# A change to a kernel

A Trainium2 kernel in raw Bass. Each change is traced through the code before it is run; then its result is given, and at the end why.

## The inputs

From the reference program:

~~~python
kernel_name = 'mk_decoder_preln_d2_seqx_r4_db0a2b'
~~~

The reference program's inputs, by name, type and shape:

~~~text
x: float32 [16, 112, 256]
ctx_1024: float32 [16, 375, 256]
mask_Bx1xSxS2_if1: int32 [16, 1, 112, 375]
mask_Bx1xSxS2_bk0: bool [16, 1, 112, 375]
L0_attn_qkv_w: float32 [3072, 256]
L0_attn_z_w: float32 [1024, 256]
L0_attn_b_w: float32 [8, 256]
L0_attn_a_w: float32 [8, 256]
L0_attn_conv_w: float32 [3072, 1, 4]
L0_attn_dt_bias: float32 [8]
L0_attn_A_log: float32 [8]
L0_attn_norm_w: float32 [128]
L0_attn_out_w: float32 [256, 1024]
L0_xattn_Wv: float32 [256, 256]
L0_xattn_Wk: float32 [256, 256]
L0_xattn_Wq: float32 [256, 256]
L0_xattn_Wo: float32 [256, 256]
L0_xattn_bo: float32 [256]
L0_ffn_gate_w: float32 [8, 256]
L0_ffn_gate_b: float32 [8]
L0_ffn_expert_w: float32 [8, 256, 256]
L0_ffn_expert_b: float32 [8, 256]
L1_attn_Wq: float32 [256, 256]
L1_attn_Wk: float32 [256, 256]
L1_attn_Wv: float32 [256, 256]
L1_xattn_Wq: float32 [256, 256]
L1_xattn_bq: float32 [256]
L1_xattn_Wk: float32 [256, 256]
L1_xattn_bk: float32 [256]
L1_xattn_Wv: float32 [256, 256]
L1_xattn_bv: float32 [256]
L1_xattn_Wo: float32 [256, 256]
L1_xattn_bo: float32 [256]
L1_ffn_w1_w: float32 [1024, 256]
L1_ffn_w1_s: float32 [1024]
L1_ffn_w2_w: float32 [1024, 256]
L1_ffn_w2_s: float32 [1024]
L1_ffn_h1_w: float32 [1024, 1024]
L1_ffn_h1_s: float32 [1024]
L1_ffn_h2_w: float32 [1024, 1024]
L1_ffn_h2_s: float32 [1024]
L1_ffn_w3_w: float32 [256, 1024]
L1_ffn_w3_s: float32 [256]
~~~

## The kernel

This version passes the check below. Parts that the changes do not touch are left out, as marked.

~~~python
from contextlib import ExitStack
import numpy as np
import concourse.bass as bass
from concourse import mybir
F32 = mybir.dt.float32
BF16 = mybir.dt.bfloat16
I32 = mybir.dt.int32
U8 = mybir.dt.uint8
ACT = mybir.ActivationFunctionType
ALU = mybir.AluOpType
AXX = mybir.AxisListType.X
B, T, D = 16, 112, 256
S2 = 375
KD = D // 128
G = 4
GT = G * T
NG = B // G
HEADS, DK = 8, 128
# ... lines 19 to 32 left out
NEAR, MID, FAR = PAIR, 2 * PAIR, 3 * PAIR
AHEAD = 8
RINGS = 9
UNITS = HEADS * NG
LN_GDN, LN_MOE, LN_ATTN, LN_FFN = 0, 4, 8, 12
SIGNALS = """
const kq_w0 kq_w1 vz_w0 vz_w1 w_gdn w_x0 w_moe w_attn w_x1 w_ffn x_in0 x_in1 x_in2 x_in3 c_ident c_ba c_gdn setup_dve setup_act setup_pool out_done hidden_w0 hidden_w1
# ... lines 40 to 46 stand in the diff
logits route ex gateT_ps gateT bias bias_x expert moe_x
fold qk q_sb v_ps v_sb A_S A_soft A_P A_PT_ps A_PT A_PV attn_x
w12 silu h0 h12 combined mixed gelu y_ps y ffn_x
"""
def nth(unit, per, n=0):
    return unit * per + n + 1
# ... lines 53 to 58 left out
def two(ap):
    return ap.rearrange("p (g d) -> p g d", g=2)
def heads_of(ap):
    return ap.rearrange("p (h t) -> p h t", h=XH)
def memory(nc, ctx):
    k = Box()
    def sb(name, shape, dt=F32):
        return ctx.enter_context(nc.sbuf_tensor(name, shape, dt))
    k.x = sb("x", [T, B, D])
    k.ident = sb("ident", [128, 128])
    k.before = sb("before", [T, T])
# ... lines 70 to 80 left out
    k.norm_w = sb("norm_w", [128, 1])
    k.gdn_out_w = sb("gdn_out_w", [128, HEADS, D])
    k.xw = [{n: sb(f"x{n}{l}", [128, KD, D]) for n in ("q", "k", "v", "o")} for l in range(2)]
    k.xb_row = [sb(f"xo_bias{l}", [128, D]) for l in range(2)]
# ... lines 85 to 94 left out
    k.expert_w = sb("expert_w", [128, KD, EXPERTS * D])
    k.expert_b = sb("expert_b", [EXPERTS, D])
    k.attn_w = sb("attn_w", [128, KD, 3 * D])
    k.w12 = sb("w12", [128, 2, KD, HID])
    k.hw = [sb(f"h{n}_w", [128, HT, HID]) for n in (1, 2)]
    k.w3 = sb("w3", [128, HT, D])
    k.hid_s = sb("hid_s", [128, 4, HT])
    k.w3_s = sb("w3_s", [T, D])
    k.stats = sb("stats", [T, G, 6])
    k.mean_var = sb("mean_var", [T, G, 2])
    k.var_eps = sb("var_eps", [T, G])
    k.rstd = sb("rstd", [T, G])
    k.xn = sb("xn", [T, G, D])
# ... lines 108 to 110 left out
    k.silu = sb("silu", [128, 2, GT])
    k.small = sb("small", [T, 16, G * EXPERTS])
    k.soft = sb("soft", [128, G, T])
    mixed = sb("mixed", [128, GT])
    k.soft_max = sb("soft_max", [T, 4, G])
    k.ps = ctx.enter_context(nc.psum_tensor("ps", [128, 8, 512], F32))
    late = k.hw[1][:, :, :].rearrange("p a b -> p (a b)")
    late1 = k.hw[0][:, :, :].rearrange("p a b -> p (a b)")
# ... lines 119 to 125 stand in the diff
    k.gamma = k.big_a[0:T, 1, :]
    k.fade_i = p3(k.big_a[0:T, 5, :])
    k.gam_s, k.gam_i = p3(k.big_a[0:T, 2, :]), p3(k.big_a[0:T, 3, :])
    k.qT, k.kT = ([k.big_b[:, n, :] for n in pair] for pair in ((0, 6), (1, 4)))
    k.vT, k.zT = (k.big_b[:, n, :] for n in (2, 3))
    k.oT = k.big_b[:, 4, :]
    k.sz = [k.big_b[:, 5, :], k.big_b[:, 6, :]]
    k.M = [four(w) for w in (k.big_a[0:T, 4, 0:G * FAR], spare[:, 2 * G * DK:2 * G * DK + G * FAR])]
    k.R = [p3(k.big_a[0:T, 6, :]), p3(k.big_b[0:T, 7, :])]
    at = 2 * G * DK + G * FAR
    k.A, k.A_less = four(spare[:, at:at + G * MID]), four(spare[:, at + G * MID:at + G * FAR])
# ... lines 137 to 179 left out
    k.c_xn = k.xn[:, 2, :]
    k.oa = k.big_b[:, 0, :]
    k.on = k.big_b[0:T, 1, 0:D]
# ... lines 183 to 190 left out
    silu = k.silu[:, :, :].rearrange("p a b -> p (a b)")
# ... lines 192 to 207 left out
def ln_dve_stats(dve, k, s, n, first):
    if n:
        dve.wait_ge(s["xn"], n)
    for j in range(G):
        ins = dve.bn_stats(k.stats[:, j, :], k.x[:, first + j, :])
# ... lines 213 to 215 left out
        ins = dve.bn_aggr(k.mean_var[:, j, :], k.stats[:, j, :])
    ins.then_inc(s["ln"], 1)
    dve.wait_ge(s["ln"], nth(n, 3, 1))
    dve.tensor_scalar(k.var_eps[:, :], k.mean_var[:, :, 1], 1e-5, None, ALU.add).then_inc(s["ln"], 1)
def ln_dve_scale(dve, k, s, n, first):
    dve.wait_ge(s["ln_rstd"], n + 1)
    for j in range(G):
        ins = dve.tensor_scalar(k.xn[:, j, :], k.x[:, first + j, :], k.mean_var[:, j, 0:1], k.rstd[:, j:j + 1],
                                ALU.subtract, ALU.mult)
    ins.then_inc(s["xn"], 1)
def ln_pool(pool, k, s, n):
    pool.wait_ge(s["ln"], nth(n, 3, 2))
    pool.tensor_tensor(k.rstd[:, :], k.var_eps[:, :], k.minus_half[:, :], ALU.pow).then_inc(s["ln_rstd"], 1)
# ... lines 229 to 231 left out
def ln_pe_half(pe, k, s, n, c, bank):
    pe.wait_ge(s["xn"], n + 1)
    for j in range(G):
        ins = pe.transpose(k.ps[:, bank, j * T:(j + 1) * T], k.xn[:, j, c * 128:(c + 1) * 128], k.ident[0:T, 0:T])
    ins.then_inc(s["lnT"], 1)
def ln_copy(eng, k, s, n, c, bank, dst, done):
    eng.wait_ge(s["lnT"], nth(n, KD, c))
    if done == "lnT_act":
        eng.activation(dst, k.ps[:, bank, 0:GT], ACT.Copy).then_inc(s[done], 1)
# ... lines 241 to 243 left out
def start_tiles(k):
# ... lines 245 to 249 left out
    rstd = flat[:, 4 * n + 3 * B:4 * n + 4 * B]
# ... lines 251 to 259 left out
def start_dve_stats(dve, k, s, g):
    gates, mean_var, var, rstd, stats = start_tiles(k)
    dve.wait_ge(s[f"x_in{g}"], 16)
    for q in range(G * g, G * g + G):
        ins = dve.bn_stats(stats[:, q, :], k.x[:, q, :])
# ... lines 265 to 267 left out
        ins = dve.bn_aggr(mean_var[:, q, :], stats[:, q, :])
# ... lines 269 to 271 left out
    dve.tensor_scalar(var[:, at], mean_var[:, at, 1], 1e-5, None, ALU.add).then_inc(s["ln"], 1)
def start_dve_scale(dve, k, s, g):
    gates, mean_var, var, rstd, stats = start_tiles(k)
# ... lines 275 to 279 left out
        ins = dve.tensor_scalar(start_xn(k, g)[:, j, :], k.x[:, q, :], mean_var[:, q, 0:1], rstd[:, q:q + 1],
                                ALU.subtract, ALU.mult)
    ins.then_inc(s["xn"], 1)
# ... lines 283 to 291 left out
        ins = dve.tensor_copy(bb[:, b, at, :], ba[:, :, 0:HEADS])
    ins.then_inc(s["ba_in"], 1)
def start_dve_gate_out(dve, k, s, b):
# ... lines 295 to 298 left out
    dve.tensor_scalar(bb[:, b], bb[:, b], 1.0, None, ALU.add).then_inc(s["gates"], 1)
# ... lines 300 to 304 left out
    dve.scalar_tensor_tensor(k.gate_rows[:, 1, :, at], t2[:, b].rearrange("p s h -> p h s"), -1.0,
                             k.decay[:, :].unsqueeze(2).to_broadcast([T, HEADS, BATCH]), ALU.mult, ALU.mult).then_inc(s["gates"], 1)
def start_pool_root(pool, k, s, g):
    gates, mean_var, var, rstd, stats = start_tiles(k)
    at = slice(G * g, G * g + G)
    pool.wait_ge(s["ln"], nth(g, 3, 2))
    pool.tensor_tensor(rstd[:, at], var[:, at], k.minus_half[:, :], ALU.pow).then_inc(s["ln_rstd"], 1)
def start_pe_turn(pe, k, s, g):
    pe.wait_ge(s["xn"], g + 1)
# ... lines 314 to 327 left out
        ins = pe.matmul(k.ps[0:16, gate_bank(g), 0:GT], k.ba_w[:, c, :], k.gdn_xT[:, g, c, :], start=(c == 0), stop=(c == KD - 1))
# ... lines 329 to 332 left out
        ins = pe.transpose(k.ps[0:T, gate_bank(g), GT + j * 16:GT + (j + 1) * 16], k.gate_cols[g % 2][:, PER_SEQ[j]], k.ident[0:16, 0:16])
    ins.then_inc(s["ba_t"], 1)
def start_act_copy(act, k, s, g):
    for c, done in enumerate(("lnT_act", "lnT_dve")):
        act.wait_ge(s["lnT"], nth(g, KD, c))
        act.activation(k.gdn_xT[:, g, c, :], k.ps[:, turn_banks(g)[c], 0:GT], ACT.Copy).then_inc(s[done], 1)
def start_act_gates(act, k, s, g):
# ... lines 340 to 342 left out
    act.activation(k.gate_cols[g % 2], k.ps[0:16, gate_bank(g), 0:GT], ACT.Copy).then_inc(s["ba_sb"], 1)
def start_act_soft_plus(act, k, s, b):
# ... lines 345 to 348 left out
    act.activation(t1[:, b], t1[:, b], ACT.Exp, scale=-1.0).then_inc(s["soft_plus"], 1)
    act.activation(bb[:, b], bb[:, b], ACT.Exp, scale=-1.0).then_inc(s["soft_plus"], 1)
    act.wait_ge(s["soft_plus"], nth(b, 4, 1))
    act.activation(t1[:, b], t1[:, b], ACT.Ln, bias=1.0).then_inc(s["soft_plus"], 1)
PER_SEQ = [slice(j * T, (j + 1) * T) for j in range(G)]
# ... lines 354 to 360 left out
def is_late(u):
    return u >= UNITS - AHEAD
def gate_z_bank(f):
    return 2 if is_late(f - 1) else 4
def out_banks(u):
    return (7, 6) if u == UNITS - 1 else (0, 4)
# ... lines 367 to 371 left out
def invert_row(dve, k, s, h, t):
    first = (2 * (BLOCK - 1) + 1) * h + 2 * (t - 1)
    if t == 1:
        dve.wait_ge(s["ni_in"], 32 * (h + 1))
        if h:
            dve.wait_ge(s["td_w"], 32 * h)
    if first:
        dve.wait_ge(s["tri"], first)
# ... lines 380 to 382 left out
    dve.tensor_tensor(tmp, NI.unsqueeze(1).to_broadcast([128, t, t]), TI[:, 0:t, 0:t], ALU.mult).then_inc(s["tri"], 1)
    dve.wait_ge(s["tri"], first + 1)
    dve.tensor_reduce(TI[:, 0:t, t], tmp, AXX, ALU.add).then_inc(s["tri"], 1)
def rows_first(dve, k, s, h):
    dve.wait_ge(s["tri"], (2 * (BLOCK - 1) + 1) * (h + 1) - 1)
    dve.tensor_copy(k.TIn.rearrange("p (t c) -> p t c", t=BLOCK),
                    k.TI.rearrange("p (c t) -> p t c", c=BLOCK)).then_inc(s["tri"], 1)
def join(eng, k, s, h, part):
# ... lines 391 to 394 left out
    def product(rows, cols):
        eng.tensor_tensor(tmp, halves(rows).unsqueeze(2).to_broadcast([128, HALF, BLOCK, BLOCK]),
                          cols.rearrange("p (a b) -> p a b", a=BLOCK).unsqueeze(1).to_broadcast([128, HALF, BLOCK, BLOCK]),
                          ALU.mult).then_inc(s["pair"], 1)
    if part == 0:
        eng.wait_ge(s["c_in"], 32 * (h + 1))
        eng.wait_ge(s["pair_in"], 64 * (h + 1))
        if h:
            eng.wait_ge(s["pair"], first)
        product(k.B_half, k.C_full)
    elif part == 1:
        eng.wait_ge(s["pair"], first + 1)
        eng.tensor_reduce(halves(k.Z_half), tmp, AXX, ALU.add).then_inc(s["pair"], 1)
    elif part == 2:
        eng.wait_ge(s["pair"], first + 2)
        product(k.Z_half, k.A_full)
    else:
        eng.wait_ge(s["pair"], first + 3)
        if h:
            eng.wait_ge(s["off_w"], 32 * h)
        eng.tensor_reduce(halves(k.E_half), tmp, AXX, ALU.add).then_inc(s["pair"], 1)
def gdn_pe(pe, k, s):
    ps = k.ps
    def project(w, c_in, bank, done):
        for c in range(KD):
            ins = pe.matmul(ps[:, bank, 0:GT], w[:, c, :], c_in[:, c, :], start=(c == 0), stop=(c == KD - 1))
        ins.then_inc(s[done], 1)
    def keys(a, slot):
# ... lines 423 to 425 left out
        earlier = a if a >= AHEAD else a - 1
# ... lines 427 to 437 left out
        elif slot == 4:
            pe.wait_ge(s["conv_kq"], nth(a, 6, 2))
            for c in PER_SEQ:
                ins = pe.matmul(ps[0:T, k_bank, c], kT[:, c], kT[:, c], start=True, stop=True)
            ins.then_inc(s["kk"], 1)
        elif slot == 3:
            pe.wait_ge(s["cum"], a + 1)
            if a:
                pe.wait_ge(s["gamma"], a)
# ... lines 447 to 453 stand in the diff
        elif slot == 10:
            pe.wait_ge(s["conv_kq"], nth(a, 6, 5))
            for c in PER_SEQ:
                ins = pe.matmul(ps[0:T, q_bank, c], kT[:, c], qT[:, c], start=True, stop=True)
            ins.then_inc(s["kq"], 1)
    def values(f, slot):
        h, g = f // NG, f % NG
        if slot == 6:
            pe.wait_ge(s[f"vz_w{h % 2}"], 16 * (h // 2 + 1))
            if f:
                pe.wait_ge(s["W0"], f)
# ... lines 465 to 467 left out
        elif slot == 8:
            if is_late(f - 1):
                pe.wait_ge(s["N0"], UNITS)
                pe.wait_ge(s["sz"], f)
            elif f >= 2:
                pe.wait_ge(s["gdn_x"], f - 1)
            project(k.vz_w[h % 2][:, Z_], k.gdn_xT[:, g], gate_z_bank(f), "proj_vz")
        elif slot == 13:
            pe.wait_ge(s["conv_v"], nth(f, 3, 2))
            for j, c in enumerate(PER_SEQ):
                ins = pe.transpose(ps[0:T, 3, j * DK:(j + 1) * DK], k.vT[:, c], k.ident[:, :])
            ins.then_inc(s["vtok"], 1)
    def solve(u, part):
        h, g = u // NG, u % NG
        M, R = k.M[u % 2], k.R[u % 2]
        if part == "M":
            pe.wait_ge(s["N0"], u + 1)
            pe.wait_ge(s[f"dn_in{h % 2}"], 192 * (h // 2 + 1))
            if is_late(u):
                pe.wait_ge(s["QG"], UNITS)
                pe.wait_ge(s["M"], u)
            elif u:
                pe.wait_ge(s["R_sum"], u)
            for j, c in enumerate(PER_SEQ):
                ins = pe.matmul(ps[0:T, matrix_bank(u), j * FAR:(j + 1) * FAR], k.N0[u % RINGS][:, c],
                                k.Dn[h % 2][:, g * G + j, 0:FAR], start=True, stop=True)
            ins.then_inc(s["M_ps"], 1)
        elif part == "R":
            pe.wait_ge(s["QG"], max(u + 1, AHEAD))
            if u:
                pe.wait_ge(s["R"], u)
            for j, c in enumerate(PER_SEQ):
                ins = pe.matmul(ps[0:T, 7, c], k.Dn[h % 2][:, g * G + j, :], k.QG[u % RINGS][:, c], start=True, stop=True)
            ins.then_inc(s["R_ps"], 1)
        elif part == "Y1":
            pe.wait_ge(s["M"], u + 1)
            pe.wait_ge(s["R"], u + 1)
            for j in range(G):
                ins = pe.matmul(ps[0:FAR, 5, j * FAR:(j + 1) * FAR], M[:, j, :], R[:, j, NEAR:], start=(j == 0), stop=True,
                                skip_group_check=True)
            ins.then_inc(s["Y1"], 1)
        elif part == "Y2":
            pe.wait_ge(s["A"], u + 1)
            for j in range(G):
                ins = pe.matmul(ps[0:MID, 5, j * FAR + NEAR:(j + 1) * FAR], M[0:FAR, j, 0:MID], k.A[0:FAR, j, :],
                                start=False, stop=True, skip_group_check=True)
            ins.then_inc(s["Y2"], 1)
        elif part == "Y3":
            pe.wait_ge(s["less"], u + 1)
            for j in range(G):
                ins = pe.matmul(ps[0:NEAR, 5, j * FAR + MID:(j + 1) * FAR], M[0:FAR, j, 0:NEAR], k.A_less[0:FAR, j, :],
                                start=False, stop=True, skip_group_check=True)
            ins.then_inc(s["Y3"], 1)
    def out_of(u):
        pe.wait_ge(s["R_sum"], u + 1)
# ... lines 523 to 544 stand in the diff
                ins = pe.matmul(ps[0:T, out_banks(u)[j // 2], (j % 2) * D:(j % 2 + 1) * D], k.oT[:, j * T:(j + 1) * T],
                                k.gdn_out_w[:, u // NG, :], start=True, stop=True)
                if u == UNITS - 1 and j == 1:
# ... lines 548 to 553 stand in the diff
    keys(0, 0)
    start_pe_turn(pe, k, s, 2)
    start_pe_gates(pe, k, s, 1)
    keys(0, 2)
    start_pe_tokens(pe, k, s, 0)
    start_pe_tokens(pe, k, s, 1)
# ... lines 560 to 576 left out
    for a in range(3, AHEAD + 1):
        for slot in (4, 0, 3, 10, 2):
            if slot in (4, 10):
                keys(a - 1, slot)
            elif a < AHEAD:
# ... lines 582 to 584 left out
            values(0, 8)
    values(0, 13)
    solve(0, "M")
    solve(0, "R")
    for u in range(UNITS - AHEAD):
        a = u + AHEAD
# ... lines 591 to 598 stand in the diff
            tail(u - 1, 4)
        solve(u, "Y3")
        keys(a, 4)
        values(u + 1, 6)
# ... lines 603 to 608 stand in the diff
    for u in range(UNITS - AHEAD, UNITS):
        more = is_unit(u + 1)
        solve(u, "Y1")
        if more:
            values(u + 1, 6)
# ... lines 614 to 620 stand in the diff
            solve(u + 1, "M")
        solve(u, "Y3")
        tail(u - 1, 4)
        if more:
            solve(u + 1, "R")
        out_of(u)
        if more:
# ... lines 628 to 638 stand in the diff
        h = a // NG
        k_bank, q_bank = key_banks(a)
        kT, qT = key_tiles(k, a)
        if slot == 0:
            act.wait_ge(s["proj_kq"], 2 * a + 1)
            act.activation(kT, ps[:, k_bank, 0:GT], ACT.Copy, scale=k.taps[:, h, 1, TAPS - 1:TAPS]).then_inc(s["tap_kq"], 1)
        elif slot == 2:
            act.wait_ge(s["proj_kq"], 2 * a + 2)
            act.activation(qT, ps[:, q_bank, 0:GT], ACT.Copy, scale=k.taps[:, h, 0, TAPS - 1:TAPS]).then_inc(s["tap_kq"], 1)
# ... lines 648 to 652 left out
    def values(f, slot):
        h = f // NG
        if slot == 6:
            act.wait_ge(s["proj_vz"], 2 * f + 1)
            act.activation(k.vT, ps[:, 3, 0:GT], ACT.Copy, scale=k.taps[:, h, 2, TAPS - 1:TAPS]).then_inc(s["tap_v"], 1)
        elif slot == 8:
            act.wait_ge(s["proj_vz"], 2 * f + 2)
            act.activation(k.zT, ps[:, gate_z_bank(f), 0:GT], ACT.Tanh, scale=0.5).then_inc(s["tanh"], 1)
        elif slot == 13:
            act.wait_ge(s["vtok"], f + 1)
            if f >= 2:
                act.wait_ge(s["O"], f - 1)
            act.activation(k.W0[f % 2], ps[0:T, 3, 0:G * DK], ACT.Copy).then_inc(s["W0"], 1)
    def solve(u, part):
        if part == "R":
            act.wait_ge(s["R_ps"], u + 1)
            if u >= 2:
                act.wait_ge(s["O"], u - 1)
            act.activation(k.R[u % 2], p3(ps[0:T, 7, 0:GT]), ACT.Copy).then_inc(s["R"], 1)
        elif part == "A":
            act.wait_ge(s["Y1"], u + 1)
            if u:
                act.wait_ge(s["less"], u)
# ... lines 676 to 690 stand in the diff
    act.activation(k.decay[:, :], k.decay[:, :], ACT.Exp).then_inc(s["setup_act"], 1)
    start_act_copy(act, k, s, 0)
    start_act_gates(act, k, s, 0)
    start_act_copy(act, k, s, 1)
    act.wait_ge(s["c_gdn"], 112)
    keys(0, 0)
# ... lines 697 to 702 left out
    act.wait_ge(s["setup_pool"], 1)
# ... lines 704 to 714 left out
    for a in range(3, AHEAD):
        for slot in (0, 3, 2):
            keys(a, slot)
        if a == NG + 1:
            values(0, 6)
            values(0, 8)
    values(0, 13)
# ... lines 722 to 729 stand in the diff
        keys(a, 3)
# ... lines 731 to 741 stand in the diff
            values(u + 1, 8)
            solve(u + 1, "R")
            squares(u)
            values(u + 1, 13)
# ... lines 746 to 752 stand in the diff
    ps = k.ps
    def other_taps(h, n, bank, dst, tapped, done, at):
        dve.wait_ge(s[tapped[0]], tapped[1])
        for i in range(1, TAPS):
            dve.scalar_tensor_tensor(p3(dst)[:, :, i:], p3(ps[:, bank, 0:GT])[:, :, 0:T - i],
                                     k.taps[:, h, n, TAPS - 1 - i:TAPS - i], p3(dst)[:, :, i:], ALU.mult, ALU.add).then_inc(s[done], 1)
            if i < TAPS - 1:
                dve.wait_ge(s[done], at + i)
    def keys(a, slot):
# ... lines 762 to 768 left out
        elif slot == 4:
            dve.wait_ge(s["kk"], a + 1)
            dve.wait_ge(s["gam"], nth(a, 4, 2))
            if a >= RINGS:
                dve.wait_ge(s["M_ps"], a - RINGS + 1)
                old = (a - RINGS) // NG
                dve.wait_ge(s[f"nd_w{old % 2}"], 256 * (old // 2 + 1))
            dve.tensor_tensor(p3(k.N0[a % RINGS]), p3(ps[0:T, k_bank, 0:GT]), k.gam_s, ALU.mult).then_inc(s["N0"], 1)
        elif slot == 10:
            dve.wait_ge(s["kq"], a + 1)
            dve.wait_ge(s["gam"], nth(a, 4, 3))
            if a >= RINGS:
                dve.wait_ge(s["R_ps"], a - RINGS + 1)
            dve.tensor_tensor(p3(k.QG[a % RINGS]), p3(ps[0:T, q_bank, 0:GT]), k.gam_i, ALU.mult).then_inc(s["QG"], 1)
    def values(f, slot):
# ... lines 784 to 786 left out
        elif slot == 9:
            dve.wait_ge(s["tanh"], f + 1)
            if is_late(f - 1):
                dve.wait_ge(s["gated"], f - 1)
            dve.scalar_tensor_tensor(k.sz[f % 2], k.zT, 1.0, ps[:, gate_z_bank(f), 0:GT], ALU.add, ALU.mult).then_inc(s["sz"], 1)
    def solve(u, part):
        y_ps = four(ps[0:FAR, 5, 0:G * FAR])
        if part == "M":
            dve.wait_ge(s["M_ps"], u + 1)
            if u >= 2:
                dve.wait_ge(s["Y3"], u - 1)
            dve.tensor_tensor(k.M[u % 2], four(ps[0:T, matrix_bank(u), 0:G * FAR]),
                              k.off_blocks[:, 0:FAR].unsqueeze(1).to_broadcast([T, G, FAR]), ALU.mult).then_inc(s["M"], 1)
        elif part == "less":
            dve.wait_ge(s["Y2"], u + 1)
            if u:
                dve.wait_ge(s["Y3"], u)
            dve.tensor_tensor(k.A_less[0:FAR], y_ps[:, :, MID:], k.A[0:FAR, :, NEAR:], ALU.subtract).then_inc(s["less"], 1)
        elif part == "R":
            dve.wait_ge(s["Y3"], u + 1)
            R = k.R[u % 2][0:FAR, :, NEAR:]
            dve.tensor_tensor(R, R, y_ps, ALU.add).then_inc(s["R_sum"], 1)
# ... lines 809 to 825 stand in the diff
            invert_row(dve, k, s, h, t)
    start_dve_stats(dve, k, s, 0)
    for g in range(1, NG):
        start_dve_stats(dve, k, s, g)
        start_dve_scale(dve, k, s, g - 1)
    start_dve_scale(dve, k, s, NG - 1)
# ... lines 832 to 836 left out
    for a in range(1, AHEAD + 1):
        for slot in (2, 4, 3, 10):
# ... lines 839 to 852 left out
            elif a < AHEAD:
                keys(a, slot)
        if a == 2:
            dve.tensor_scalar(k.norm_w[:, :], k.norm_w[:, :], 0.5, None, ALU.mult).then_inc(s["setup_dve"], 1)
    values(0, 9)
    solve(0, "M")
    for u in range(UNITS - AHEAD):
        a = u + AHEAD
# ... lines 861 to 864 left out
        if u:
            tail(u - 1, 3)
        solve(u, "less")
        keys(a, 3)
        if u:
            tail(u - 1, 5)
        solve(u, "R")
# ... lines 872 to 884 left out
        solve(u + 1, "M")
# ... lines 886 to 889 left out
    for u in range(UNITS - AHEAD, UNITS):
# ... lines 891 to 899 left out
        tail(u - 1, 3)
        solve(u, "less")
        if more:
            values(u + 1, 7)
            values(u + 1, 9)
            solve(u + 1, "M")
        else:
            cross_head_dve(dve, k, s, 0, 0)
        solve(u, "R")
# ... lines 909 to 912 left out
        tail(u - 1, 5)
    cross_head_dve(dve, k, s, 0, 1)
    for slot in (3, 5):
        if slot == 5:
            mask_rows(dve, k, s, 0)
        tail(UNITS - 1, slot)
def gdn_pool(pool, k, s):
    def sums(a):
# ... lines 921 to 925 left out
        pool.tensor_tensor(k.soft[0:T, :, :], k.before[:, :].unsqueeze(1).to_broadcast([T, G, T]),
                           k.beta_decay[:, 1, h, g, :].unsqueeze(2).to_broadcast([T, G, T]), ALU.mult).then_inc(s["cum"], 1)
    def fades(a):
# ... lines 929 to 934 left out
        for tile, mask in ((k.fade_s, k.minus_strict), (k.fade_i, k.upto)):
            pool.tensor_tensor(tile, mask[:, :].unsqueeze(1).to_broadcast([T, G, T]), beta, ALU.mult).then_inc(s["gam"], 1)
    def gammas(a):
        pool.wait_ge(s["gamma"], a + 1)
        pool.wait_ge(s["gam"], nth(a, 4, 1))
        if a:
            pool.wait_ge(s["N0"], a)
            pool.wait_ge(s["QG"], a)
# ... lines 943 to 951 stand in the diff
    pool.wait_ge(s["xn"], NG)
    for tile in k.Dn:
        pool.memset(tile, 0.0).then_inc(s["zeros"], 1)
    pool.wait_ge(s["c_gdn"], 112)
    sums(0)
    fades(0)
# ... lines 958 to 964 left out
    for a in range(2, AHEAD):
        gammas(a)
        if a + 2 <= AHEAD:
# ... lines 968 to 971 left out
    for u in range(UNITS - AHEAD):
        h2 = head_due(u, 2)
        if u:
            sums(u + AHEAD)
        if h2 is not None:
            join(pool, k, s, h2, 0)
        gammas(u + AHEAD)
        if h2 is not None:
            join(pool, k, s, h2, 2)
        if is_unit(u + AHEAD + 1):
            fades(u + AHEAD + 1)
        root(u)
    for u in range(UNITS - AHEAD, UNITS):
        h3, h2 = head_due(u, 3), head_due(u, 2)
        if u > UNITS - AHEAD:
# ... lines 987 to 992 left out
    root(UNITS - 1)
def gdn_sp(sp, k, s, a):
    def diagonal(unit):
        h, g = unit // NG, unit % NG
        if unit % NG == 0 and h >= 2:
            sp.wait_ge(s["ni_in"], 32 * (h - 1))
            sp.wait_ge(s["c_in"], 32 * (h - 1))
# ... lines 1000 to 1011 left out
    def gather(h):
        sp.wait_ge(s[f"nd_w{h % 2}"], 256 * (h // 2 + 1))
        if h:
            sp.wait_ge(s["tri"], (2 * (BLOCK - 1) + 1) * h)
            sp.wait_ge(s["pair"], 4 * h)
        for e, at in enumerate((FIRST, SECOND)):
            sp.dma_start(square(half(k.NI, e)), pairs(k.nd[h % 2, :, :, at, at])).then_inc(s["ni_in"], 16)
        for e in range(2):
            sp.dma_start(square(half(k.C_full, e)), pairs(k.nd[h % 2, :, :, FIRST, SECOND])).then_inc(s["c_in"], 16)
    def exchange(h):
        sp.wait_ge(s["tri"], (2 * (BLOCK - 1) + 1) * (h + 1))
        if h >= 2:
            sp.wait_ge(s[f"dn_in{h % 2}"], 192 * (h // 2))
        for dram, tile in ((k.td, k.TI), (k.tn, k.TIn)):
            sp.dma_start(dram[h % 2].rearrange("e s p a b -> (e s p) (a b)"), tile).then_inc(s["td_w"], 16)
        sp.wait_ge(s["td_w"], 32 * (h + 1))
        if h:
            sp.wait_ge(s["pair"], 4 * h)
        for e in range(2):
            sp.dma_start(square(half(k.B_half, e)), pairs(k.tn[h % 2, 1, :, :, e * HALF:(e + 1) * HALF])).then_inc(s["pair_in"], 16)
            sp.dma_start(square(half(k.A_full, e)), pairs(k.td[h % 2, 0])).then_inc(s["pair_in"], 16)
        sp.wait_ge(s["zeros"], 2)
        if h >= 2:
            sp.wait_ge(s["R_ps"], NG * (h - 1))
# ... lines 1036 to 1038 left out
    def joined(h):
        sp.wait_ge(s["pair"], 4 * (h + 1))
        for e in range(2):
            sp.dma_start(pairs(k.on_d[h % 2, :, :, e * HALF:(e + 1) * HALF]), square(half(k.E_half, e))).then_inc(s["off_w"], 16)
    def spread(h):
        sp.wait_ge(s["off_w"], 32 * (h + 1))
# ... lines 1045 to 1095 left out
def cross_sp(sp, k, s, a, l):
    base = l * B
    if l == 0:
        sp.wait_ge(s["proj_kq"], 2 * UNITS)
        sp.wait_ge(s["proj_vz"], 2 * UNITS)
        cross_in_sp(sp, k, s, a, 0, 0)
        sp.wait_ge(s["O"], UNITS)
# ... lines 1103 to 1109 left out
    ps, w, n = k.ps, k.xw[l], l * B
# ... lines 1111 to 1135 left out
def cross_head_act(act, k, s, l, part):
# ... lines 1137 to 1145 left out
    elif part == 2:
        act.activation(k.Vx[n % 2][:, 2, :, 0:XD], heads_of(k.ps[0:CK, HEAD_V, KD * T:KD * T + D]), ACT.Copy).then_inc(s["V"], 1)
# ... lines 1148 to 1151 left out
def cross_norm_act(act, k, s, l, seq, bank):
    n = l * B + seq
    act.wait_ge(s["xnT"], n + 1)
    act.activation(k.xT[:, :, 0:T], k.ps[:, bank, 0:KD * T].rearrange("p (k t) -> p k t", k=KD), ACT.Copy).then_inc(s["xT"], 1)
def cross_keys_act(act, k, s, l, seq, m, bank):
# ... lines 1157 to 1160 left out
    for z in range(2):
        bias = k.k_bias[:, 2 * m + z:2 * m + z + 1] if l else k.k_keep[:, 2 + z:3 + z]
        act.activation(k.Kx[n % 2][:, z, m, :], k.ps[:, bank, 0:S2], ACT.Identity, scale=k.k_keep[:, z:z + 1],
                       bias=bias).then_inc(s["k_sb"], 1)
def cross_queries_act(act, k, s, l, seq, bank):
# ... lines 1166 to 1170 left out
    for z in range(2):
# ... lines 1172 to 1175 left out
        else:
            for m in range(KD):
                ins = act.activation(k.Qz[n % 2][:, z, m, :], k.ps[:, bank, m * T:(m + 1) * T], ACT.Identity, scale=keep,
                                     bias=k.q_bias[:, 2 * m + z:2 * m + z + 1])
    ins.then_inc(s["qz"], 1)
def cross_head_dve(dve, k, s, l, part):
    if part == 0 and l == 0:
        dve.wait_ge(s["const"], 64)
        dve.wait_ge(s["w_x0"], 80)
        dve.wait_ge(s["gdn_x"], UNITS - NG + 1)
        cross_norm_dve(dve, k, s, 0, 0, 0)
        dve.wait_ge(s["R_ps"], UNITS)
        dve.wait_ge(s["proj_vz"], 2 * UNITS)
# ... lines 1189 to 1219 left out
def cross_norm_dve(dve, k, s, l, seq, part):
    n = l * B + seq
    if part == 0:
# ... lines 1223 to 1228 left out
        dve.tensor_scalar(k.c_var[:, :], k.mean_var[:, 0, 1:2], 1e-5, None, ALU.add).then_inc(s["c_ln"], 1)
    else:
# ... lines 1231 to 1233 left out
        dve.tensor_scalar(k.c_xn, k.x[:, seq, :], k.mean_var[:, 0, 0:1], k.c_rstd[:, :], ALU.subtract, ALU.mult).then_inc(s["c_xn"], 1)
# ... lines 1235 to 1238 left out
def cross_pe(pe, k, s, l):
    ps, w, base = k.ps, k.xw[l], l * B
# ... lines 1241 to 1268 left out
    def maxima(seq, q):
# ... lines 1270 to 1273 left out
        pe.transpose(ps[:, turned_bank(Q, 0), NC * T:(NC + 1) * T], k.neg_max[:, q % 2, :], k.ident[0:T, 0:T]).then_inc(s["max_T"], 1)
# ... lines 1275 to 1320 left out
    def mask_turn(n, chunks, at, bank=7):
# ... lines 1322 to 1346 left out
    def values_01(seq):
# ... lines 1348 to 1353 left out
        values(n, 1, D).then_inc(s["v_proj"], 1)
    def values_first():
        if l == 0:
            pe.wait_ge(s["gdn_x"], UNITS)
# ... lines 1358 to 1435 left out
        before, b_q = quad_at(step - 1)
# ... lines 1437 to 1475 left out
def cross_act(act, k, s, l):
    ps, base = k.ps, l * B
# ... lines 1478 to 1483 left out
    def mask_copy(n, chunks, at, bank=7):
# ... lines 1485 to 1487 left out
        act.activation(k.mask_I[n % 2][:, chunks[0] * T:(chunks[-1] + 1) * T], ps[0:CK, bank, at:at + len(chunks) * T],
                       ACT.Copy).then_inc(s["mask_T"], 1 if len(chunks) < NC else 2)
    def queries(seq):
# ... lines 1491 to 1494 left out
        act.activation(k.Vx[n % 2][:, 2, :, 0:XD], heads_of(ps[0:CK, 7, KD * T:KD * T + D]), ACT.Copy).then_inc(s["V"], 1)
    def values_01(seq):
        n = base + seq
        act.wait_ge(s["v_proj"], n + 1)
        act.activation(k.Vx[n % 2][:, 0:2, :, 0:XD], ps[0:CK, 7, :].rearrange("p (c h d) -> p c h d", c=2, h=XH),
                       ACT.Copy).then_inc(s["V"], 1)
    def middle(seq, q):
# ... lines 1502 to 1507 left out
        elif q == 3:
# ... lines 1509 to 1513 left out
            if is_sequence(seq - 1):
# ... lines 1515 to 1519 left out
                else:
                    for c in range(KD):
                        ins = act.activation(k.onT[:, c * T:(c + 1) * T], ps[:, 7, c * T:(c + 1) * T], ACT.Identity,
                                             bias=k.xb_col[:, 2, c:c + 1])
                ins.then_inc(s["onT"], 1)
    for step in range((B + 1) * QUADS + 1):
        seq, q = quad_at(step)
        before, b_q = quad_at(step - 1)
# ... lines 1528 to 1535 left out
        elif q == 2:
            if is_sequence(seq - 1):
# ... lines 1538 to 1540 left out
                act.activation(k.oa, ps[:, 6, 0:GT], ACT.Copy).then_inc(s["oa"], 1)
# ... lines 1542 to 1562 left out
    ps, base = k.ps, l * B
# ... lines 1564 to 1608 left out
        before, b_q = quad_at(step - 1)
# ... lines 1610 to 1694 left out
        before, b_q = quad_at(step - 1)
# ... lines 1696 to 1715 left out
def gating_pe(pe, k, s, g, piece):
    ps, xT = k.ps, k.moe_xT[g % 2]
# ... lines 1718 to 1736 left out
    elif piece == 12:
# ... lines 1738 to 1741 left out
        ins.then_inc(s["bias"], 1)
def expert_pe(pe, k, s, g, n):
    ps, j, e, bank = k.ps, n // 4, 2 * (n % 4), n % 4
# ... lines 1745 to 1747 left out
        ins = pe.matmul(ps[0:T, bank, :], k.moe_xT[g % 2][:, c, j * T:(j + 1) * T], k.expert_w[:, c, e * D:(e + 2) * D],
                        start=(c == 0), stop=(c == KD - 1))
# ... lines 1750 to 1763 left out
def gating_act(act, k, s, g, piece):
# ... lines 1765 to 1772 left out
    elif piece == 11:
        act.wait_ge(s["gateT_ps"], g + 1)
        if g:
            act.wait_ge(s["bias"], g)
        act.activation(k.gateT, k.ps[0:EXPERTS, 5, 0:GT], ACT.Copy).then_inc(s["gateT"], 1)
def experts_act(act, k, s):
# ... lines 1779 to 1782 left out
    act.activation(k.attn_w[:, :, 0:D], two(k.ps[:, 5, :]), ACT.Copy).then_inc(s["fold"], 1)
    ln_copy(act, k, s, LN_ATTN, 0, 6, attn_xT(k, 0)[:, 0, :], "lnT_act")
def gating_dve(dve, k, s, g, piece):
    ps = k.ps
# ... lines 1787 to 1829 left out
    elif piece == 13:
        dve.wait_ge(s["bias"], g + 1)
        for n in range(G // 2):
            xs = k.x[:, g * G + 2 * n:g * G + 2 * n + 2, :]
            ins = dve.tensor_tensor(xs, xs, two(ps[0:T, 4 + n, :]), ALU.add)
        ins.then_inc(s["bias_x"], 1)
def expert_dve(dve, k, s, g, n):
    ps, j, e, bank = k.ps, n // 4, 2 * (n % 4), n % 4
    xs = k.x[:, g * G + j, :]
    dve.wait_ge(s["expert"], 16 * g + n + 1)
    dve.wait_ge(s["bias_x"], g + 1)
    for q in range(2):
        if 32 * g + 2 * n + q:
            dve.wait_ge(s["moe_x"], 32 * g + 2 * n + q)
        dve.scalar_tensor_tensor(xs, ps[0:T, bank, q * D:(q + 1) * D], small_tile(k, GATES[g % 2])[:, j, e + q:e + q + 1], xs,
                                 ALU.mult, ALU.add).then_inc(s["moe_x"], 1)
# ... lines 1846 to 1876 left out
    ps, q_sb = k.ps, k.big_b
# ... lines 1878 to 1933 left out
def attention_act(act, k, s):
    ps, q_sb = k.ps, k.big_b
    def queries(g):
        for n in range(KD):
            act.wait_ge(s["qk"], nth(g, KD, n))
            act.activation(q_sb[:, n, :], ps[:, Q_BANKS[n], 0:GT], ACT.Copy, scale=1.0 / 16).then_inc(s["q_sb"], 1)
# ... lines 1940 to 1948 left out
    for g in range(NG):
# ... lines 1950 to 1961 left out
        act.activation(k.PTs, ps[0:T, 1, 0:GT], ACT.Copy).then_inc(s["A_PT"], 1)
# ... lines 1963 to 1966 left out
def attention_dve(dve, k, s):
    ps = k.ps
# ... lines 1969 to 1971 left out
    for g in range(NG):
# ... lines 1973 to 1978 left out
        dve.tensor_tensor(k.soft[0:T, :, :], p3(ps[0:T, 0, 0:GT]),
                          k.causal_neg[:, :].unsqueeze(1).to_broadcast([T, G, T]), ALU.add).then_inc(s["A_soft"], 1)
# ... lines 1981 to 1986 left out
        dve.tensor_reduce(tot, k.soft[0:T, :, :], AXX, ALU.add).then_inc(s["A_soft"], 1)
# ... lines 1988 to 1997 left out
        for j in range(G):
            if j % 2 == 0:
                dve.wait_ge(s["A_PV"], 2 * g + j // 2 + 1)
            xs = k.x[:, g * G + j, :]
# ... lines 2002 to 2029 left out
def ffn_act_gate(act, k, s, g, m):
# ... lines 2031 to 2033 left out
    act.activation(k.silu[:, m % 2, :], k.ps[:, 2 + m % 2, 0:GT], ACT.Silu, scale=k.hid_s[:, 0, m:m + 1]).then_inc(s["silu"], 1)
def ffn_dve_gate(dve, k, s, g, m):
    dve.wait_ge(s["silu"], nth(g, HT, m))
    dve.wait_ge(s["w12"], nth(g, 2 * HT, 2 * m + 1))
    dve.scalar_tensor_tensor(k.big_a[:, m, :], k.ps[:, 4 + m % 2, 0:GT], k.hid_s[:, 1, m:m + 1], k.silu[:, m % 2, :],
                             ALU.mult, ALU.mult).then_inc(s["h0"], 1)
# ... lines 2040 to 2082 left out
def source_sums(dve, k, s, q, i):
# ... lines 2084 to 2093 left out
    dve.tensor_tensor(k.T2[i], k.T3[i], src[:, i, FIRST_HALF], ALU.add).then_inc(s["mixed"], 1)
# ... lines 2095 to 2098 left out
    ps = k.ps
# ... lines 2100 to 2200 left out
def ffn_act(act, k, s):
    ps = k.ps
    def gelu(dst, m, source, columns, scale):
        act.activation(dst[:, m, columns], source, ACT.Gelu, scale=scale[:, m:m + 1]).then_inc(s["gelu"], 1)
    def layer_by_halves(q):
        n = q % 2
        dst, scale = (k.big_b, k.big_a)[n], k.hid_s[:, 2 + n, :]
        def copy(m):
            act.wait_ge(s["h12"], product_done(q, 1, m))
            act.activation(first_product(k, q, m), ps[:, product_bank(1, m), FIRST_HALF], ACT.Copy).then_inc(s["gelu"], 1)
# ... lines 2211 to 2234 left out
def ffn_dve(dve, k, s):
    ps = k.ps
# ... lines 2237 to 2242 left out
    def c11_of(q, m):
# ... lines 2244 to 2248 left out
        dve.tensor_tensor(c11, first_product(k, q, m), ps[:, product_bank(2, m), FIRST_HALF], ALU.add).then_inc(s["combined"], 1)
    def combine(q, m):
# ... lines 2251 to 2255 left out
        dve.tensor_tensor(c21, first_product(k, q, m), p6, ALU.add).then_inc(s["combined"], 1)
        dve.wait_ge(s["combined"], combined_done(q, "U", m))
        dve.wait_ge(s["h12"], product_done(q, 5, m))
        dve.tensor_tensor(c12, c21, p5, ALU.add).then_inc(s["combined"], 1)
        dve.wait_ge(s["combined"], combined_done(q, "R", m))
        dve.wait_ge(s["h12"], product_done(q, 7, m))
        dve.tensor_tensor(c22, c12, p7, ALU.add).then_inc(s["combined"], 1)
        dve.tensor_tensor(c21, c21, p7, ALU.add).then_inc(s["combined"], 1)
# ... lines 2264 to 2267 left out
        dve.tensor_tensor(c12, c12, p3, ALU.add).then_inc(s["combined"], 1)
        dve.wait_ge(s["combined"], combined_done(q, "W", m))
        dve.wait_ge(s["h12"], product_done(q, 4, m))
        dve.tensor_tensor(c21, c21, p4, ALU.add).then_inc(s["combined"], 1)
    for g in range(NG):
# ... lines 2273 to 2301 left out
        for n, j in enumerate(RESULTS):
            dve.wait_ge(s["y_ps"], G * g + n + 1)
            dve.tensor_tensor(y[:, j, :], ps[0:T, 4 + j, 0:D], k.w3_s[:, :], ALU.mult).then_inc(s["y"], 1)
            dve.wait_ge(s["y"], G * g + n + 1)
            xs = k.x[:, g * G + j, :]
            dve.tensor_tensor(xs, xs, y[:, j, :], ALU.add).then_inc(s["ffn_x"], 1)
# ... lines 2308 to 2313 left out
def sync_program(sp, k, s, a, out):
# ... lines 2315 to 2318 left out
    sp.dma_start(k.ident[:, :], a["ident"]).then_inc(s["c_ident"], 16)
# ... lines 2320 to 2325 left out
    for tile, name in ((k.taps[:, :, :, :], "taps"), (k.before[:, :], "before"), (k.upto[:, :], "upto"),
                       (k.minus_strict[:, :], "minus_strict"), (k.norm_w[:, :], "norm_w"),
# ... lines 2328 to 2365 left out
def vector_program(dve, k, s):
    gdn_dve(dve, k, s)
    cross_dve(dve, k, s, 0)
    experts_dve(dve, k, s)
    attention_dve(dve, k, s)
    cross_dve(dve, k, s, 1)
# ... lines 2372 to 2377 stand in the diff
    cross_pool(pool, k, s, 0)
    experts_pool(pool, k, s)
    attention_pool(pool, k, s)
    cross_pool(pool, k, s, 1)
    ffn_pool(pool, k, s)
def decoder(nc, a, out):
# ... lines 2384 to 2391 left out
def lay_out(i):
# ... lines 2393 to 2406 left out
    a["ident"] = np.eye(128, dtype=f)
# ... lines 2408 to 2421 left out
    a["norm_w"] = c(i["L0_attn_norm_w"].reshape(128, 1))
    a["gdn_out_w"] = rows_of(c(i["L0_attn_out_w"].T))
    quads = np.arange(D).reshape(KD, 4, 2, XD).transpose(0, 2, 1, 3).reshape(D)
    for n in "qkvo":
        for l, w in enumerate((i[f"L0_xattn_W{n}"].T, i[f"L1_xattn_W{n}"])):
# ... lines 2427 to 2435 left out
    a["expert_w"] = rows_of(c(i["L0_ffn_expert_w"].transpose(1, 0, 2).reshape(D, EXPERTS * D)))
# ... lines 2437 to 2458 left out
~~~

## The check

Each version is built for the chip and then run in the instruction-level simulator with its race detector on. The run must end, and the outputs must be finite and agree with the reference within bounds. A version can fail by a data race, a semaphore race, a deadlock, NaN or inf, wrong values, a read of memory that it has not written, or a refusal by the build. The simulator fills memory that was never written with NaN and refuses most reads of bytes that still belong to an earlier tile.

## Change 1, to the kernel above

~~~diff
--- before.py
+++ after.py
@@ -40,7 +40,7 @@
 ln ln_rstd xn lnT lnT_act lnT_dve
 ba ba_sb ba_t ba_in soft_plus gates
 zeros proj_kq tap_kq conv_kq proj_vz tap_v conv_v cum kk tanh sz logG gamma gam kq N0 QG vtok W0
-nd_w0 nd_w1 ni_in c_in tri td_w pair_in pair off_w dn_in0 dn_in1 M_ps M R_ps R Y1 A Y2 less Y3 R_sum O squares o_var o_rstd On oT gated out gdn_x
+nd_w0 nd_w1 ni_in c_in tri td_w pair_in pair off_w dn_in0 dn_in1 M_ps M R_ps R Y1 A Y2 less Y3 R_sum O squares mean o_var o_rstd gated out gdn_x
 ctx0 ctx1 mask_in0 mask_in1 k_bias
 c_ln c_rstd c_xn k_proj k_sb xnT xT q_proj qz v_proj V mask mask01 mask_T_ps mask_T S max max_T qx ST
 exp weights0 weights PV oa c_oT inv on x_bias onT_ps onT o_proj c_x
@@ -119,7 +119,8 @@
     k.gdn_xT = late[:, 0:NG * KD * GT].rearrange("p (g k t) -> p g k t", g=NG, k=KD)
     spare = late[0:T, NG * KD * GT:]
     k.W0 = [spare[:, n * G * DK:(n + 1) * G * DK] for n in range(2)]
-    k.On = k.xn[:, 0:2, :].rearrange("p a b -> p (a b)")
+    k.squared = k.silu[:, 0, :]
+    k.mean_col = sb("mean_col", [128, 1])
     k.beta_decay = k.small[:, 0:8, :].rearrange("p a b -> p (a b)").rearrange("p (n h g j) -> p n h g j", n=2, g=NG, j=G)
     k.gate_rows = k.small[:, 0:8, :].rearrange("p a b -> p (a b)").rearrange("p (n h s) -> p n h s", n=2, h=HEADS)
     k.gate_cols = [k.big_b[0:16, n, :] for n in (3, 5)]
@@ -447,7 +448,8 @@
             else:
                 pe.wait_ge(s["ba_in"], 1)
             if a > AHEAD:
-                pe.wait_ge(s["On"], a - AHEAD)
+                pe.wait_ge(s["squares"], a - AHEAD)
+                pe.wait_ge(s["gated"], a - AHEAD)
             for j, c in enumerate(PER_SEQ):
                 ins = pe.matmul(ps[0:T, 6, c], k.soft[0:T, j, :], k.upto[:, :], start=True, stop=True)
             ins.then_inc(s["logG"], 1)
@@ -523,22 +525,23 @@
         pe.wait_ge(s["W0"], u + 1)
         pe.wait_ge(s["gamma"], min(u + AHEAD + 1, UNITS))
         if u:
-            pe.wait_ge(s["On"], u)
-        for j in range(G):
-            ins = pe.matmul(ps[0:T, 6, j * DK:(j + 1) * DK], k.R[u % 2][:, j, :], k.W0[u % 2][:, j * DK:(j + 1) * DK],
-                            start=True, stop=True)
+            pe.wait_ge(s["squares"], u)
+            pe.wait_ge(s["gated"], u)
+        for j, c in enumerate(PER_SEQ):
+            ins = pe.matmul(ps[:, 6, c], k.W0[u % 2][:, j * DK:(j + 1) * DK], k.R[u % 2][:, j, :], start=True, stop=True)
         ins.then_inc(s["O"], 1)
     def tail(u, slot):
         if slot == 2:
-            pe.wait_ge(s["On"], u + 1)
-            pe.wait_ge(s["sz"], min(u + 2, UNITS))
-            if is_late(u):
+            pe.wait_ge(s["squares"], u + 1)
+            if u:
                 pe.wait_ge(s["gdn_x"], u)
-            for j in range(G):
-                ins = pe.transpose(ps[:, 4, j * T:(j + 1) * T], k.On[:, j * DK:(j + 1) * DK], k.ident[0:T, 0:T])
-            ins.then_inc(s["oT"], 1)
+            for j, c in enumerate(PER_SEQ):
+                ins = pe.matmul(ps[0:T, 0, j:j + 1], k.squared[:, c], k.mean_col[:, :], start=True, stop=True)
+            ins.then_inc(s["mean"], 1)
         elif slot == 4:
             pe.wait_ge(s["gated"], u + 1)
+            pe.wait_ge(s["o_var"], u + 1)
+            pe.wait_ge(s["sz"], min(u + 2, UNITS))
             if u:
                 pe.wait_ge(s["gdn_x"], u)
             for j in range(G):
@@ -548,6 +551,7 @@
                     ins.then_inc(s["out"], 1)
             ins.then_inc(s["out"], 1)
     pe.wait_ge(s["c_ident"], 16)
+    pe.wait_ge(s["setup_pool"], 2)
     start_pe_turn(pe, k, s, 0)
     start_pe_gates(pe, k, s, 0)
     start_pe_turn(pe, k, s, 1)
@@ -591,8 +595,6 @@
         keys(a, 0)
         solve(u, "Y1")
         keys(a, 2)
-        if u:
-            tail(u - 1, 2)
         solve(u, "Y2")
         keys(a, 3)
         if u:
@@ -603,6 +605,7 @@
         out_of(u)
         values(u + 1, 8)
         keys(a, 10)
+        tail(u, 2)
         solve(u + 1, "M")
         solve(u + 1, "R")
         values(u + 1, 13)
@@ -614,7 +617,8 @@
         else:
             pe.wait_ge(s["sz"], UNITS)
             cross_head_pe(pe, k, s, 0, 0)
-        tail(u - 1, 2)
+        if u > UNITS - AHEAD:
+            tail(u - 1, 2)
         solve(u, "Y2")
         if more:
             values(u + 1, 8)
@@ -628,11 +632,9 @@
             values(u + 1, 13)
     cross_head_pe(pe, k, s, 0, 1)
     cross_head_pe(pe, k, s, 0, 3)
-    for slot in range(4):
-        tail(UNITS - 1, slot)
+    tail(UNITS - 1, 2)
     cross_head_pe(pe, k, s, 0, 2)
-    for slot in (4, 5):
-        tail(UNITS - 1, slot)
+    tail(UNITS - 1, 4)
 def gdn_act(act, k, s):
     ps = k.ps
     def keys(a, slot):
@@ -676,15 +678,14 @@
             act.activation(k.A[0:FAR], four(ps[0:FAR, 5, 0:G * FAR])[:, :, NEAR:], ACT.Copy).then_inc(s["A"], 1)
     def squares(u):
         act.wait_ge(s["O"], u + 1)
-        for j in range(G):
-            ins = act.activation(k.On[:, j * DK:(j + 1) * DK], ps[0:T, 6, j * DK:(j + 1) * DK], ACT.Square, scale=DK ** -0.5,
-                                 accum_out=k.var_eps[:, j:j + 1])
-        ins.then_inc(s["squares"], 1)
-    def scale_out(u):
-        act.wait_ge(s["o_rstd"], u + 1)
-        for j in range(G):
-            ins = act.activation(k.On[:, j * DK:(j + 1) * DK], ps[0:T, 6, j * DK:(j + 1) * DK], ACT.Copy, scale=k.rstd[:, j:j + 1])
-        ins.then_inc(s["On"], 1)
+        if u:
+            act.wait_ge(s["mean"], u)
+        act.activation(k.squared, ps[:, 6, 0:GT], ACT.Square).then_inc(s["squares"], 1)
+    def mean(u):
+        act.wait_ge(s["mean"], u + 1)
+        if u:
+            act.wait_ge(s["o_rstd"], u)
+        act.activation(k.var_eps[:, :], ps[0:T, 0, 0:G], ACT.Copy, bias=1e-6).then_inc(s["o_var"], 1)
     def exp_table():
         act.activation(k.soft_max[:, 3, 0:1], k.minus_half[:, 0:1], ACT.Exp)
     act.wait_ge(s["c_ba"], 48)
@@ -722,8 +723,6 @@
     solve(0, "R")
     for u in range(UNITS - AHEAD):
         a = u + AHEAD
-        if u:
-            scale_out(u - 1)
         keys(a, 0)
         solve(u, "A")
         keys(a, 2)
@@ -731,11 +730,13 @@
         values(u + 1, 6)
         squares(u)
         values(u + 1, 8)
+        mean(u)
         solve(u + 1, "R")
         values(u + 1, 13)
     for u in range(UNITS - AHEAD, UNITS):
         more = is_unit(u + 1)
-        scale_out(u - 1)
+        if u > UNITS - AHEAD:
+            mean(u - 1)
         solve(u, "A")
         if more:
             values(u + 1, 6)
@@ -746,7 +747,7 @@
     squares(UNITS - 1)
     act.wait_ge(s["const"], 64)
     cross_head_act(act, k, s, 0, 1)
-    scale_out(UNITS - 1)
+    mean(UNITS - 1)
     for part in (0, 2, 3, 4):
         cross_head_act(act, k, s, 0, part)
 def gdn_dve(dve, k, s):
@@ -809,17 +810,21 @@
     def tail(u, slot):
         g = u % NG
         if slot == 3:
-            dve.wait_ge(s["oT"], u + 1)
-            if u == 0:
+            dve.wait_ge(s["squares"], u + 1)
+            if u:
+                dve.wait_ge(s["out"], u)
+            else:
                 dve.wait_ge(s["setup_dve"], 1)
-            dve.scalar_tensor_tensor(k.oT, ps[:, 4, 0:GT], k.norm_w[:, 0:1], k.sz[u % 2], ALU.mult, ALU.mult).then_inc(s["gated"], 1)
+            dve.scalar_tensor_tensor(k.oT, ps[:, 6, 0:GT], k.norm_w[:, 0:1], k.sz[u % 2], ALU.mult, ALU.mult).then_inc(s["gated"], 1)
         elif slot == 5:
             dve.wait_ge(s["out"], u + 1)
-            for n in range(G // 2):
-                xs = k.x[:, g * G + 2 * n:g * G + 2 * n + 2, :]
-                if u == UNITS - 1 and n == 1:
+            dve.wait_ge(s["o_rstd"], u + 1)
+            for j in range(G):
+                xs = k.x[:, g * G + j, :]
+                if u == UNITS - 1 and j == 2:
                     dve.wait_ge(s["out"], u + 2)
-                ins = dve.tensor_tensor(xs, xs, two(ps[0:T, out_banks(u)[n], :]), ALU.add)
+                ins = dve.scalar_tensor_tensor(xs, ps[0:T, out_banks(u)[j // 2], (j % 2) * D:(j % 2 + 1) * D], k.rstd[:, j:j + 1], xs,
+                                               ALU.mult, ALU.add)
             ins.then_inc(s["gdn_x"], 1)
     def rows(h, ts):
         for t in ts:
@@ -943,9 +948,9 @@
         pool.tensor_tensor(k.gam_s, p3(k.gamma), k.fade_s, ALU.mult).then_inc(s["gam"], 1)
         pool.tensor_tensor(k.gam_i, p3(k.gamma), k.fade_i, ALU.mult).then_inc(s["gam"], 1)
     def root(u):
-        pool.wait_ge(s["squares"], u + 1)
-        pool.tensor_scalar(k.var_eps[:, :], k.var_eps[:, :], 1e-6, None, ALU.add).then_inc(s["o_var"], 1)
         pool.wait_ge(s["o_var"], u + 1)
+        if u:
+            pool.wait_ge(s["gdn_x"], u)
         pool.tensor_tensor(k.rstd[:, :], k.var_eps[:, :], k.minus_half[:, :], ALU.pow).then_inc(s["o_rstd"], 1)
     for g in range(NG):
         start_pool_root(pool, k, s, g)
@@ -2372,6 +2377,7 @@
     ffn_dve(dve, k, s)
 def gpsimd_program(pool, k, s):
     pool.memset(k.minus_half[:, :], -0.5).then_inc(s["setup_pool"], 1)
+    pool.memset(k.mean_col[:, :], 1.0 / DK).then_inc(s["setup_pool"], 1)
     pool.wait_ge(s["setup_pool"], 1)
     gdn_pool(pool, k, s)
     pool.wait_ge(s["const"], 64)
~~~

### Trace

1. The hunks in order.
 - Signals: `On` and `oT` go, `mean` comes.
 - Memory: `k.On` goes. `k.squared = k.silu[:, 0, :]` (128 x 448 fp32) and `mean_col` [128, 1] come.
 - PE `keys` slot 3: the guard on bank 6 becomes `squares` and `gated`.
 - PE `out_of`: O is produced transposed in bank 6, same guards.
 - PE `tail` 2: four one-column matmuls into bank 0, columns 0 to 3. `tail` 4 gains `o_var` and `sz`.
 - PE start: waits `setup_pool` 2. The calls of `tail(.,2)` move.
 - ACT: `squares` writes `k.squared`; `mean` writes `var_eps`; `scale_out` goes.
 - DVE: `tail` 3 reads bank 6; `tail` 5 scales by `rstd`.
 - Pool: `root` waits `o_var` and `gdn_x`; one memset is added.

2. Algebra. The old product was R^T W0, [112, 128] per sequence. The new one has W0 stationary and R moving, so it gives [128, 112], the transpose that `oT` needs. Four blocks fill 448 of the 512 columns of bank 6. The mean matmul sums squares over 128 partitions times 1/128 and gives [112, 1] per j. The bias 1e-6 is added in the copy. The factor rstd is per token, so it commutes with `norm_w`, `sz` and the projection. `k.rstd[:, j:j + 1]` scales sequence j, and `out_banks(u)[j // 2]` with `(j % 2) * D` matches the writer. The values agree with the old form.

3. Operands. fp32 matmuls from SBUF go to PSUM, ACT and DVE read PSUM, and Pool touches only SBUF. DVE takes one PSUM tensor per instruction, as the Trainium skill's PSUM page requires. `mean_col` is written by the second Pool memset and PE waits `setup_pool` 2 at its start. The printed waits for 1 on ACT and Pool still mean the first memset. `mean_col` costs one small column.

4. Is bank 6 overwritten while O(u) is read? `squares(u)` waits O u+1; DVE `tail(u,3)` waits `squares` u+1, so the two readers do not overlap. PE `out_of(u+1)` and `keys(u+1+AHEAD,3)` wait both `squares` u+1 and `gated` u+1. The logG read is closed by `gamma` min(u+9, 32). At u=31, the output into bank 6 waits `gated` 32. Closed.

5. Bank 0. `tail(u,2)` waits `squares` u+1 and, for u>=1, `gdn_x` u, so the add of unit u-1 has read bank 0. `tail(u,4)` waits `o_var` u+1, so ACT has read the four columns before the projection covers them. At u=0 the first write comes earlier than the old first write of bank 0. Could a startup key product still be there? PE passed `pe.wait_ge(s["QG"], max(u + 1, AHEAD))`, which is 8, in `solve(0,"R")`, so all startup QG reads are over. Closed for the gdn part.

6. Bank 4 holds z for early units and half the output. `tail(u-1,4)` waits `sz` u+1, so z of unit u is consumed. `values(u+1,8)` waits `gdn_x` u. For late units z sits in bank 2. No overlap.

7. Same-engine read of `k.sz`. The old path through `oT` implied `sz`. Does the new `tail(u,3)` still see it? For u>=1, DVE waits `out` u, whose PE group `tail(u-1,4)` waited `sz` u+1. For u=0, `values(0,9)` precedes DVE `solve(0,"M")`. PE Y1 waits `M` 1, then come O 1 and `squares` 1, which DVE waits; VectorE's queue is strict FIFO and M's result comes after sz. Overwriting `sz[f%2]` follows `gdn_x` f-1 through z and tanh, or `gated` f-1 when late. It holds.

8. Small buffers. `oT` is rewritten after `out` u. `k.squared` is rewritten after `mean` u. `var_eps` is rewritten after `o_rstd` u. `rstd` is rewritten after `gdn_x` u, and DVE reads it after `o_rstd` u+1. Each pair of writer and reader is ordered both ways. Other views of `k.silu` (line 191 on) are left out.

9. Main loop by hand. u=0: PE runs `out_of(0)`, z, `keys(8,10)`, then `tail(0,2)` with `squares` 1. ACT runs `squares(0)`, z, then `mean(0)`, giving `o_var` 1. Pool `root(0)` gives `o_rstd` 1. u=1: DVE `tail(0,3)` gives `gated` 1; PE `keys(9,3)` passes; `tail(0,4)` gives `out` 1; DVE `tail(0,5)` gives `gdn_x` 1. Then `tail(1,2)` passes. u=12: `tail(12,2)` wants `gdn_x` 12, which needs `out` 12 from earlier in the same PE trip and `o_rstd` 12 from trip 11. No cycle.

10. The seam at u=24. The main loop has done `tail(23,2)`, `mean(23)` and `root(23)`, and the guards `u > UNITS - AHEAD` skip repeats. At u=25 PE runs `tail(24,2)` wanting `squares` 25 and `gdn_x` 24, both from trip 24. Late `tail(u-1,4)` wants `sz` u+1, written in the previous trip. Counts meet.

11. The end. Last-unit `out` reaches 33, and DVE waits it before j=2, the first read of bank 6. ACT `mean(31)` now waits a PE product that follows `cross_head_pe` parts 1 and 3, where `scale_out(31)` waited only on Pool. Would PE part 1 or 3 need ACT parts 0, 2, 3 or 4, or a Pool root that follows `root(31)`? PE parts at lines 1111 to 1135 and Pool lines 987 to 992 are left out, so this cannot be followed. At u=31 part 0 cannot need ACT's cross head, since ACT starts it after `squares(31)`. Likewise the cross head's use of bank 0 before `tail(31,2)` is not shown.

12. Weighing. Every printed pair is ordered and the arithmetic agrees. The riskiest new access is the mean product into bank 0, closed by `gdn_x` before it and `o_var` after it. The remaining exposure is the last unit beside the cross head: a possible hang through `mean(31)`, or a clash on bank 0, neither shown by a printed line. The forecast is a pass.

Verdict before the run: it passes the check (chance of passing: 64 in 100).

### Result

The version passed the check. It also gave the right result on a Trainium2 chip.

## Why change 1 passed

A near version failed with a data race:

~~~text
PsumBankConflict: PSUM bank conflict (core 0): DVE READ(ps) and the earlier Activation READ(ps) both use PSUM bank 6, partitions 0-31, and nothing orders them: the earlier instruction is Activation instruction #296 and engine DVE is only synchronized with Activation instructions through #294.
Prior Instruction I-13184 : ACT Activation wait:S[s_mean]>=24 out=[dt.float32@silu_set:[[896, 128], [1, 448]]] in=[dt.float32@ps_set+3072:[[4096, 128], [1, 448]], 0, 1, 0] func=ActivationFunctionType.Square  update:S[s_squares]++1
[cut]
~~~

From that version to this one:

~~~diff
--- before.py
+++ after.py
@@ -811,5 +811,5 @@
         g = u % NG
         if slot == 3:
-            dve.wait_ge(s["O"], u + 1)
+            dve.wait_ge(s["squares"], u + 1)
             if u:
                 dve.wait_ge(s["out"], u)
~~~

The weak place is bank 6. `squares(u)` reads it with `act.activation(k.squared, ps[:, 6, 0:GT], ACT.Square)`, and DVE `tail(u,3)` reads it for `k.oT`. Both need only O(u), but two reads of one PSUM bank on different engines still conflict. The rule comes from the Trainium skill's PSUM page, which says ScalarE and VectorE reads of one bank and quadrant collide, and the message applies the same rule.

`dve.wait_ge(s["squares"], u + 1)` closes it. The increment sits on the Square instruction itself, so DVE starts after that read completes.

The near version had `dve.wait_ge(s["O"], u + 1)` there. That orders DVE after the PE writes, not after the Square of the same unit. Its message names an Activation read with `func=ActivationFunctionType.Square` and `S[s_mean]>=24`, which is `squares(24)`, against a DVE read of bank 6. The DVE instruction is not printed; it is likely `tail(24,3)`. DVE was ordered only through Activation #294, while the Square is #296.

PE may refill the bank only after `squares` and `gated`, which covers both readers. The near version on a chip: not run.

The trace in hindsight. The forecast was right. Step 4 decided it: `squares` u+1 before `tail(u,3)` orders the two readers of bank 6, and `squares` with `gated` orders the next write.

Step 11 is false in "the first read of bank 6": `tail(31,3)` already reads `ps[:, 6, 0:GT]`. The wait for `out` 33 precedes the first read of the second output half in that bank.

Step 6 is too broad in "For late units z sits in bank 2": `gate_z_bank(f)` tests `is_late(f - 1)`, so unit 24, the first late unit, still has its z in bank 4. The waits that step 6 names for bank 4 (`gdn_x` 23 before that z is written, `sz` 25 before `tail(23,4)`) cover it.

Step 5's "Closed for the gdn part" rests on left-out lines. `key_banks` is not printed, and `keys(8,10)` precedes `tail(0,2)`, while the quoted wait for `QG` 8 does not cover QG of unit 8. Step 11 left open the cross head around `mean(31)` and bank 0. The pass shows no hang and no reported conflict in either place, without showing the lines that order them.

To carry over. When a change lets a second engine read a PSUM bank that another engine also reads, check that one reader waits on the other's completion; a shared wait on the producer is not enough.
